# A change to a kernel

A Trainium2 kernel in raw Bass. Each change is traced through the code before it is run; then its result is given, and at the end why.

## The inputs

From the reference program:

~~~python
kernel_name = 'mk_decoder_postln_d1_seqx_r8_cc8c5e'
~~~

The reference program's inputs, by name, type and shape:

~~~text
x: float32 [32, 64, 256]
ctx_2048: float32 [32, 64, 256]
L0_attn_w_project: float32 [768, 256]
L0_attn_w_out: float32 [256, 256]
L0_xattn_Wq: float32 [64, 64]
L0_xattn_bq: float32 [64]
L0_xattn_Wk: float32 [64, 64]
L0_xattn_bk: float32 [64]
L0_xattn_Wv: float32 [64, 64]
L0_xattn_bv: float32 [64]
L0_xattn_Wo: float32 [64, 64]
L0_xattn_bo: float32 [64]
L0_ffn_w1: float32 [1024, 256]
L0_ffn_b1: float32 [1024]
L0_ffn_ln_g: float32 [1024]
L0_ffn_ln_b: float32 [1024]
L0_ffn_w2: float32 [256, 1024]
L0_ffn_b2: float32 [256]
~~~

## The kernel

This version passes the check below. Parts that the changes do not touch are left out, as marked.

~~~python
import itertools
from contextlib import ExitStack
import numpy as np
import concourse.bass as bass
from concourse import mybir
ALU = mybir.AluOpType
ACT = mybir.ActivationFunctionType
AXL = mybir.AxisListType
F32 = mybir.dt.float32
BF16 = mybir.dt.bfloat16
F16 = mybir.dt.float16
P = 128
D = 256
NPAIR = 16
SEQ = 64
SH, SD = 16, 16
XH, XC = 8, 8
INNER = 1024
# ... lines 19 to 31 left out
class Pair:
    def __init__(self, turn, off):
# ... lines 34 to 36 left out
        self.uses = turn + off // 2
        self.ring, self.rounds = off % 3, off // 3
# ... lines 39 to 43 left out
        self.sem, self.steps = sem, steps
    def at(self, pair, step):
        return self.steps * pair.v + step
def build_layer(nc, x, xT, ctx, wpT, woT, xW, xB, rows, w1T, w2T, attn_tables, rotary_tables, out):
    with ExitStack() as outer:
        es = outer
        def sb(name, shape, dt=F32):
            return es.enter_context(nc.sbuf_tensor(name, shape, dt))
        def bank(name, dt=F32):
            return es.enter_context(nc.psum_tensor(name, [P, 2048 // (4 if dt == F32 else 2)], dt))
        def sem(name):
            return es.enter_context(nc.semaphore(name))
# ... lines 56 to 60 left out
        ident, mask = att_tab[:, 0:P], att_tab[:, P:P + SEQ]
# ... lines 62 to 75 left out
        gam, bet, b1r = (row_tab[:, D + INNER * k:D + INNER * (k + 1)] for k in range(3))
# ... lines 77 to 83 left out
        halves = sb("halves", [P, NPAIR])
# ... lines 85 to 104 left out
        GROUPS = (slice(0, NPAIR - 4), slice(NPAIR - 4, NPAIR - 2), slice(NPAIR - 2, NPAIR - 1), slice(NPAIR - 1, NPAIR))
        BATCHES = (slice(0, 4), slice(4, 8), slice(8, 12), slice(12, 14), slice(14, 15), slice(15, 16))
# ... lines 107 to 175 left out
        ROWS_PIECE = (D + 3 * INNER) // 4
# ... lines 177 to 179 left out
        def wait(eng, ev, pair, step):
            eng.wait_ge(ev.sem, ev.at(pair, step))
# ... lines 182 to 187 left out
        def has(pair, back):
            return not isinstance(pair.v, int) or pair.v >= back
        def tile_at(i, n):
            return i.plus(n // 16), n % 16
        def u_transpose(pe, i, ps):
            wait(pe, u_sb, i, 1)
            for u in range(2):
                for b in range(2):
                    q = 2 * u + b
                    last = nc.tensor.transpose(ps[:, P * q:P * q + P], US[:, b, P * u:P * u + P], ident)
            last.then_inc(ut_ps.sem, 1)
        def att_transpose(pe, i, ps):
            wait(pe, u_nrm, i, 2)
            for u in range(2):
                last = nc.tensor.transpose(ps[:, P * u:P * u + P], AN[:, u].rearrange("p b c -> p (b c)"), ident)
# ... lines 203 to 206 left out
        def at_copy(act, i, g):
            wait(act, at_ps, i, 1)
            if has(i, 1):
                wait(act, xo_ps, i.plus(-1), 1)
            nc.scalar.activation(AT[:, :], g_b[g][:, 0:D], ACT.Identity, bias=xb["v"]).then_inc(at_sb.sem, 1)
        def square_sum(act, i):
            wait(act, ln2, i, 7)
            if has(i, 1):
# ... lines 215 to 217 left out
        def u_norm(dve, i, g):
            wait(dve, ut_ps, i, 1)
            sums = g_b[g][:, :].rearrange("p (n c) -> p n c", c=2 * XC)
            if has(i, 1):
# ... lines 222 to 225 left out
            nc.vector.tensor_tensor(AN[:].rearrange("p u b (h c) -> p (u b h) c", c=XC), sums[:, :, 0:XC],
                                    RD[:].unsqueeze(2).broadcast_to([P, 32, XC]), ALU.mult).then_inc(u_nrm.sem, 1)
        def norm2_stats(dve, i, g):
            wait(dve, xo_ps, i, 1)
            if has(i, 1):
                wait(dve, ln2, i.plus(-1), 7)
            wait(dve, ln1, i, 7)
            nc.vector.scalar_tensor_tensor(out=Y2[:].unsqueeze(1), in0=g_b[g][:, 0:D].unsqueeze(1), scalar=xb["o"],
                                           in1=XALL[:, bass.ds(i.v, 1), :], op0=ALU.add, op1=ALU.add).then_inc(ln2.sem, 1)
# ... lines 235 to 245 left out
        def rstd(pool, ev, i, mv, rs):
            wait(pool, ev, i, 3)
            nc.gpsimd.tensor_tensor(rs[:, 0:1], mv[:, 1:2], epsc[:], ALU.add).then_inc(ev.sem, 1)
            wait(pool, ev, i, 4)
            nc.gpsimd.tensor_tensor(rs[:, 1:2], rs[:, 0:1], half[:], ALU.pow).then_inc(ev.sem, 1)
            wait(pool, ev, i, 5)
            nc.gpsimd.tensor_scalar(rs[:, 2:3], mv[:, 0:1], rs[:, 1:2], -1.0, ALU.mult, ALU.mult).then_inc(ev.sem, 1)
        def mean_square(dve, n):
            c = GROUPS[n]
            dve.wait_ge(s_sq, c.stop)
            nc.vector.tensor_scalar(sumsq[:, c], sumsq[:, c], 1.0 / D, EPS, ALU.mult, ALU.add).then_inc(s_pow, 1)
        def mean_power(pool, n):
            c = GROUPS[n]
            pool.wait_ge(s_pow, 2 * n + 1)
            nc.gpsimd.tensor_tensor(rms[:, c], sumsq[:, c], halves[:, c], ALU.pow).then_inc(s_pow, 1)
        def factors(dve, n):
# ... lines 262 to 266 left out
            link(nc.vector.tensor_tensor(ceil1[:, c], amax[:, c], rms[:, c], ALU.mult), 1)
            link(nc.vector.tensor_scalar(ceil1[:, c], ceil1[:, c], 1e-5, None, ALU.max), 2)
            link(nc.vector.reciprocal(inv1[:, c], ceil1[:, c]), 3)
            link(nc.vector.scalar_tensor_tensor(out=mul1[:, c], in0=inv1[:, c], scalar=127.0, in1=rms[:, c],
                                                op0=ALU.mult, op1=ALU.mult), 4)
            link(nc.vector.tensor_scalar(deq1[:, c], ceil1[:, c], wmean[:, 0:1], 1.0 / 127.0, ALU.mult, ALU.mult), 5)
# ... lines 273 to 280 left out
        def quantise(pool, v):
# ... lines 282 to 284 left out
            nc.gpsimd.tensor_scalar(QB[:, v % 8, :], XALL[:, v, :], mul1[:, v:v + 1], ROUND16,
                                    ALU.mult, ALU.add).then_inc(qb.sem, 1)
        def add_row(pool, v):
            wait(pool, qb, Pair(0, v), 1)
            pool.wait_ge(ld_rows, 16 * 4)
            nc.gpsimd.tensor_tensor(XALL[:, v, :], XALL[:, v, :], b2r, ALU.add).then_inc(xb2.sem, 1)
# ... lines 291 to 311 left out
        def _(sp):
            def load_x(a):
                if has(a, 2):
                    wait(sp, ln1, a.plus(-2), 1)
                sp.dma_start(X[:, a.p, :], x[bass.ds(a.v, 1)].rearrange("o p d -> (o p) d")).then_inc(ld_x[a.p], 16)
            def load_xT(a):
                if has(a, 2):
# ... lines 319 to 321 left out
            def load_c(j):
                if has(j, 4):
# ... lines 324 to 326 left out
            def store_parts(n, j):
                if has(j, 2):
                    sp.wait_ge(expand[n][j.plus(-2).ring], NEXPAND * (j.plus(-2).rounds + 1))
                wait(sp, split[n], j, 5)
                dst = parts_hbm[n][j.p].rearrange("t r x -> r t x")
                for slots, parts in (((0, 2), (0, 2)), ((2, 4), (1, 3))) if n == "q" else (((0, 3), (0, 3)), ((3, 4), (1, 2))):
                    sp.dma_start(dst[:, slice(*slots)], part[n][:, slice(*parts)]).then_inc(stored[n][j.p], 16)
            def expand_rows(n, j):
                if has(j, 3):
                    wait(sp, e_ps, j.plus(-3), 16)
                elif n == "k":
                    sp.wait_ge(s_pad[j.ring], 2)
                sp.wait_ge(stored[n][j.p], NSTORE * (j.uses + 1))
                dst = {"q": QA, "k": KA}[n]
                for e in range(2):
                    src = parts_hbm[n][j.p].rearrange("t (e c w) x -> e c t (w x)", e=2, c=XC)[e]
                    first = src[:, 0:1].broadcast_to([XC, 3, 2 * HH * D]) if n == "q" else src[:, 0:3]
                    for g, group in enumerate((first, src[:, 1:4])):
                        low = HALF * e + 3 * XC * g
                        sp.dma_start(dst[low:low + 3 * XC, 2 * j.ring:2 * j.ring + 2].rearrange("p b h x -> p (b h x)"),
                                     group).then_inc(expand[n][j.ring], 16)
            def cross_values(a):
                if has(a, 1):
                    wait(sp, ao_ps, a.plus(-1), 1)
                wait(sp, vs_sb, a, 1)
                for b in range(2):
                    src, dst = slice(SEQ * b, SEQ * b + SEQ), slice(SEQ - SEQ * b, 2 * SEQ - SEQ * b)
# ... lines 354 to 363 left out
            def load_rows(n):
                cols = slice(ROWS_PIECE * n, ROWS_PIECE * (n + 1))
                sp.dma_start(row_tab[:, cols], rows.rearrange("(a n) -> a n", a=1)[:, cols].broadcast_to([P, ROWS_PIECE])).then_inc(ld_rows, 16)
            def max_rows(i, b):
                wait(sp, mt_sb, i, 2 * b + 2)
                for m in range(2):
                    sp.dma_start(QA[ROW_M + m:ROW_M + m + HALF + 1:HALF, 2 * i.ring + b].rearrange("e h (u t) -> e (h u) t", u=2),
                                 MR[32 * m:32 * m + 16, :]).then_inc(mrow[i.ring][b], 16)
# ... lines 372 to 428 left out
        def _(pe):
# ... lines 430 to 435 left out
            def qk_proj(a, bank):
                pe.wait_ge(ld_xT[a.p], 16 * (a.uses + 1))
# ... lines 438 to 443 left out
            def v_proj(a, bank):
                pe.wait_ge(ld_xT[a.p], 16 * (a.uses + 1))
# ... lines 446 to 449 left out
            def scores(a):
                banks = [use(g_b[r], sc_sub, a, 4 - r) for r in range(2)]
                for r in range(2):
                    rows = slice(HALF * r, HALF * r + HALF)
# ... lines 454 to 464 left out
            def transpose_p(a):
                wait(pe, s_norm, a, 1)
                for g in range(2):
                    ps = use(g_b[2 - g], pt_sb, a, g + 1)
                    for j in range(4):
                        h = 2 * (4 * g + j)
                        last = nc.tensor.transpose(ps[:, P * j:P * j + P],
                                                   SP[:, h:h + 2, :].rearrange("p h s -> p (h s)"), ident)
# ... lines 473 to 509 left out
            def max_ready(i, n):
                if n == 0:
                    pe.wait_ge(expand["q"][i.ring], NEXPAND * (i.rounds + 1))
                    pe.wait_ge(expand["k"][i.ring], NEXPAND * (i.rounds + 1))
                if has(i, 1) or n >= 2:
                    pe.wait_ge(mx_red.sem, 16 * i.v + n - 1)
            def max_head(i, n, k):
                b, u, q, low = n // 8, (n // 4) % 2, (n % 4) // 2, HALF * (1 - n % 2)
                h = 2 * q + k
                m = nc.tensor.matmul(mx_b[n % 2][:, D * k:D * k + D],
                                     QA[low:low + K_MAX, 2 * i.ring + b, h, P * u:P * u + P],
                                     KA[low:low + K_MAX, 2 * i.ring + b, h, :], start=True, stop=True)
# ... lines 522 to 527 left out
            def max_transpose(i, b, g):
                ps = use(g_b[g], mt_sb, i, 2 * b + 2)
                wait(pe, mx_red, i, 8 * b + 8)
                nc.tensor.matmul(ps[0:16, 0:P], MX[:, b].rearrange("p e h u -> p (e h u)"), ident,
                                 start=True, stop=True).then_inc(mt_ps.sem, 1)
            def exp_ready(i, n):
                b = n // 8
                if n % 8 == 0:
                    pe.wait_ge(mrow[i.ring][b], NMROW * (i.rounds + 1))
                if has(i, 1) or n >= 2:
                    pe.wait_ge(e_sb.sem, 16 * i.v + n - 1)
            def exp_head(i, n, k):
                b, s4, sc, low = n // 8, (n // 4) % 2, (n // 2) % 2, HALF * (n % 2)
                h = 2 * s4 + k
                m = nc.tensor.matmul(e_b[n % 2][:, D * k:D * k + D],
                                     KA[low:low + K_EXP, 2 * i.ring + b, h, P * sc:P * sc + P],
                                     QA[low:low + K_EXP, 2 * i.ring + b, h, :], start=True, stop=True)
                if k == 1:
                    m.then_inc(e_ps.sem, 1)
            def pv_quad(i, m):
                b, s4, sc = m // 4, (m // 2) % 2, m % 2
                if m % 4 == 0:
                    wait(pe, xv_sb, i, 1)
                    if b == 0 and has(i, 1):
# ... lines 552 to 633 left out
            def idle_products(n):
                for _ in range(n):
# ... lines 636 to 673 left out
        def _(act):
            def qk_copy(a, bank):
                wait(act, qk_ps, a, 1)
                if has(a, 1):
# ... lines 678 to 681 left out
            def v_copy(a, bank):
                wait(act, vs_ps, a, 1)
                if has(a, 1):
# ... lines 685 to 687 left out
                for b in range(2):
                    rows = slice(SEQ * b, SEQ * b + SEQ)
# ... lines 690 to 696 left out
            def pt_copy(a):
                for g in range(2):
                    wait(act, pt_ps, a, g + 1)
                    if has(a, 1):
# ... lines 701 to 703 left out
            def ao_copy(a):
                wait(act, ao_ps, a, 1)
                if has(a, 1):
                    wait(act, op_ps, a.plus(-1), 1)
                nc.scalar.activation(AO[:].rearrange("p c t -> p (c t)"), g_b[2][:, 0:D], ACT.Copy).then_inc(ao_sb.sem, 1)
            def mt_copy(i, b, g):
                wait(act, mt_ps, i, b + 1)
                before = i.plus(b - 1)
                if b == 1 or has(i, 1):
                    act.wait_ge(mrow[before.ring][1 - b], NMROW * (before.rounds + 1))
                nc.scalar.activation(MR[0:16, :], g_b[g][0:16, 0:P], ACT.Copy, scale=-1.0).then_inc(mt_sb.sem, 1)
            def exp_tile(i, n):
                wait(act, e_ps, i, n + 1)
                if has(i, 1) or n >= 4:
# ... lines 718 to 720 left out
            def u_copy(i):
                wait(act, pv, i, 8)
                if has(i, 1):
# ... lines 724 to 728 left out
            def xv_copy(v):
                wait(act, xv_ps, v, 1)
                if has(v, 2):
# ... lines 732 to 812 left out
        def k_mask(eng, ops, a, c, ev):
            wait(eng, qk_sb, a, 1)
            if has(a, 1):
                wait(eng, sc_ps, a.plus(-1), 1)
            ops.tensor_tensor(KM[:, c], QK[:, 2 + c, :].unsqueeze(1).broadcast_to([P, 4, P]),
                      kmask.unsqueeze(2).broadcast_to([P, 4, P]), ALU.mult).then_inc(ev[c].sem, 1)
# ... lines 819 to 822 left out
        def self_norm(eng, ops, a):
            wait(eng, s_sum, a, 2)
            ops.tensor_tensor(SP[:], SP[:], srec[:].unsqueeze(2).broadcast_to([P, SH, SEQ]),
                              ALU.mult).then_inc(s_norm.sem, 1)
        def split_parts(eng, ops, n, j):
# ... lines 828 to 830 left out
            ops.tensor_tensor(full[n][:], a, b, ALU.add).then_inc(ev.sem, 1)
            if has(j, 1):
                eng.wait_ge(stored[n][1 - j.p], NSTORE * (j.plus(-1).uses + 1))
            s0, s1, s2 = PART_SLOT[n]
            ops.tensor_tensor(part[n][:, s0, :], a, b, ALU.add).then_inc(ev.sem, 1)
# ... lines 836 to 842 left out
        def _(dve):
# ... lines 844 to 849 left out
            def minus_max(a, r):
                wait(dve, sc_sub, a, 2 - r)
                if r == 1 and has(a, 1):
# ... lines 853 to 857 left out
            def self_sum(a):
                wait(dve, s_exp, a, 2)
                if has(a, 1):
                    wait(dve, s_norm, a.plus(-1), 1)
                nc.vector.tensor_reduce(ssum[:], SP[:], AXL.X, ALU.add).then_inc(s_sum.sem, 1)
                wait(dve, s_sum, a, 1)
                nc.vector.reciprocal(srec[:], ssum[:]).then_inc(s_sum.sem, 1)
            def norm1_stats(a):
                wait(dve, op_ps, a, 1)
                dve.wait_ge(ld_x[a.p], 16 * (a.uses + 1))
                if has(a, 1):
                    wait(dve, ln1, a.plus(-1), 7)
                nc.vector.tensor_tensor(Y1[:], g_b[1][:, 0:D], X[:, a.p, :], ALU.add).then_inc(ln1.sem, 1)
# ... lines 871 to 874 left out
            def rotate(n, bank, j):
                wait(dve, ro_ps[n], j, 1)
                if has(j, 1):
                    wait(dve, split[n], j.plus(-1), 2)
                for m, tab in ((0, cos), (1, sin)):
                    nc.vector.scalar_tensor_tensor(out=rot[n][:, m, :], in0=bank[:, D * m:D * m + D],
                                                   scalar=xb[n + "AB"[m]], in1=tab[:],
                                                   op0=ALU.add, op1=ALU.mult).then_inc(ro_sb[n].sem, 1)
            def max_tile(i, n):
                b, u, q, e = n // 8, (n // 4) % 2, (n % 4) // 2, 1 - n % 2
                wait(dve, mx_ps, i, n + 1)
                if n % 8 == 0 and has(i, 1):
# ... lines 887 to 890 left out
            def mt_low(i, b, g):
                wait(dve, mt_sb, i, 2 * b + 1)
                nc.vector.scalar_tensor_tensor(out=MR[32:48, :], in0=g_b[g][0:16, 0:P], scalar=-1.0, in1=MR[0:16, :],
                                               op0=ALU.mult, op1=ALU.subtract).then_inc(mt_sb.sem, 1)
            def weight_clip(n, step):
                w, q, k, c = WEIGHTS[n]
                cols = slice(512 * c, 512 * c + 512)
                if step == 0:
                    dve.wait_ge(s_wround, n + 1)
                    nc.vector.tensor_scalar(w[:, cols], w[:, cols], ROUND, 1.0, ALU.subtract, ALU.min).then_inc(s_wclip, 1)
                else:
                    dve.wait_ge(s_wclip, 4 * (n // 2) + n % 2 + 1)
                    nc.vector.tensor_scalar(q[:].rearrange("p k n -> p (k n)")[:, cols], w[:, cols],
                                            -1.0, None, ALU.max).then_inc(s_wclip, 1)
            def early_bias(v):
                wait(dve, f_ps, Pair(0, v), 1)
                dve.wait_ge(ld_rows, 16 * 4)
                for c in range(2):
                    cols = slice(512 * c, 512 * c + 512)
                    nc.vector.scalar_tensor_tensor(out=HLO[:, v, cols], in0=mx_b[c][:, :], scalar=deq1[:, v:v + 1],
                                                   in1=b1r[:, cols], op0=ALU.mult, op1=ALU.add).then_inc(f_sb, 1)
            def weight_scale():
                dve.wait_ge(s_wtot, 1)
                nc.vector.tensor_reduce(wtot[:], g_b[2][:, 0:8].rearrange("p (k c) -> p k c", k=2), AXL.X, ALU.add).then_inc(s_wq, 1)
                dve.wait_ge(s_wq, 1)
                nc.vector.tensor_scalar(wmean[:], wtot[:], 1.0 / (D * INNER), 1e-5, ALU.mult, ALU.max).then_inc(s_wq, 1)
# ... lines 917 to 919 left out
            for r in range(2):
                own = slice(HALF * r, HALF * r + HALF)
                nc.vector.tensor_copy(identb[own, :].rearrange("p (b t) -> p b t", b=2),
                                      ident[own, own].unsqueeze(1).broadcast_to([HALF, 2, HALF])).then_inc(s_tab, 1)
# ... lines 924 to 968 left out
            def prologue():
# ... lines 970 to 978 left out
                nc.vector.tensor_copy(identh[:], ident).then_inc(s_tab, 1)
# ... lines 980 to 997 left out
        def _(pool):
# ... lines 999 to 1003 left out
            for t, v in ((ones, 1.0), (halves, -0.5), (rnd, ROUND), (rnd16, ROUND16), (nrnd16, -OFF16)):
# ... lines 1005 to 1016 left out
                    k_mask(pool, nc.gpsimd, p1, c, km)
                wait(pool, km[1], p1, 1)
                ones_rows(nc.gpsimd, 2)
                pool.wait_ge(s_pad[2], 2)
                rstd(pool, ln1, p0, mv1, rs1)
                self_norm(pool, nc.gpsimd, p1)
                for c in range(2):
                    k_mask(pool, nc.gpsimd, p2, c, km)
                split_parts(pool, nc.gpsimd, "k", p1)
            def row_parts(steps):
                mid, low, own = slice(32, 64), slice(64, 96), slice(0, 96)
                for k in steps:
                    if k > 0:
                        pool.wait_ge(s_bp, k)
                    if k == 0:
                        ins = nc.gpsimd.memset(sel[:], 0.0)
                    elif k < 4:
                        ins = nc.gpsimd.memset(sel[32 * (k - 1):32 * (k - 1) + 1], 1.0)
                    elif k == 4:
                        pool.wait_ge(ld_rows, 16 * 4)
                        ins = nc.gpsimd.tensor_copy(BP[own], bet[own])
                    elif k == 5:
                        ins = nc.gpsimd.tensor_tensor(BR[own], bet[own], BP[own], ALU.subtract)
                    elif k == 6:
                        ins = nc.gpsimd.tensor_copy(BP[mid], BR[mid])
                    elif k == 7:
                        ins = nc.gpsimd.tensor_copy(BP[low], BR[low])
                    elif k == 8:
                        ins = nc.gpsimd.tensor_tensor(BR[low], BR[low], BP[low], ALU.subtract)
                    else:
                        ins = nc.gpsimd.tensor_copy(BP[low], BR[low])
                    ins.then_inc(s_bp, 1)
                pool.wait_ge(s_bp, steps.stop)
            def body(i):
                prev, j, a = i.plus(-1), i.plus(2), i.plus(3)
                if real(j):
                    rstd(pool, ln1, j, mv1, rs1)
                if fresh(a):
                    for c in range(2):
                        k_mask(pool, nc.gpsimd, a, c, km)
                if i.v in (NPAIR - 3, NPAIR - 1):
                    mean_power(pool, i.v // (NPAIR - 1))
                if real(j):
                    split_parts(pool, nc.gpsimd, "q", j)
                if i.v in (10, 11, 12):
                    wait(pool, split["q"], j, 5)
                    row_parts((range(0, 5), range(5, 8), range(8, 10))[i.v - 10])
                if real(a):
                    self_norm(pool, nc.gpsimd, a)
                for v in {NPAIR - 3: range(0, 6), NPAIR - 2: range(8, 12)}.get(i.v, ()):
                    quantise(pool, v)
                if i.v == NPAIR - 2:
                    for v in range(0, 4):
                        add_row(pool, v)
                if real(prev):
                    rstd(pool, ln2, prev, mv2, rs2)
                for v in {NPAIR - 3: range(6, 8), NPAIR - 1: range(12, 14)}.get(i.v, ()):
                    quantise(pool, v)
                if i.v == NPAIR - 2:
                    for v in range(4, 12):
                        add_row(pool, v)
                if real(a):
                    split_parts(pool, nc.gpsimd, "k", a)
            prologue()
            bodies(pool, body)
        phase_a.close()
        g_b.pop()
        es = outer
        HHI = sb("HHI", [P, NPAIR - EARLY, INNER])
        SQ = sb("SQ", [P, INNER])
        Q2 = sb("Q2", [P, 2, INNER])
        Q2T = sb("Q2T", [P, 2, 8, P], BF16)
        sth, nmh = sb("sth", [P, 2, 12]), sb("nmh", [P, 2, 1])
        sc = sb("sc", [P, NPAIR, 8])
        Z, stz, nmz = sb("Z", [P, 3, D]), sb("stz", [P, 2, 6]), sb("nmz", [P, 2, 1])
        base, root = sb("base", [P, 2, 3]), sb("root", [P, 4, 3])
        O = sb("O", [P, 2, D])
        silu = event("silu")
        gelu, hn, shift = event("gelu"), event("hn", 3), event("shift")
        SPLIT = 384
        s_dg, s_low = event("s_dg"), event("s_low")
        zs, zg, n_ps, ymax, sqr = event("zs"), event("zg"), event("n_ps"), event("ymax"), event("sqr")
        mom, DG = sb("mom", [P, 2, 6]), sb("DG", [P, 2, P])
        eps3, s_eps = sb("eps3", [P, 3]), sem("s_eps")
        s_base, s_root, fac = sem("s_base"), sem("s_root"), event("fac", 4)
        qd, q2_ps, q2_sb, z_ps = event("qd"), event("q2_ps"), event("q2_sb"), event("z_ps")
        zn, zshift, on = event("zn", 3), event("zshift"), event("on")
        st_o = [sem(f"st_o{p}") for p in range(2)]
        b1_banks = outer.enter_context(ExitStack())
        es = b1_banks
        t_b = [bank(f"t_b{n}", F16) for n in range(2)]
        f_b = [es.enter_context(nc.psum_tensor(f"f_b{n}", [P, INNER], F32)) for n in range(2)]
        b1_banks.close()
        es = outer
        tail_banks.close()
        n_b = [es.enter_context(nc.psum_tensor(f"n_b{n}", [P, INNER], F32)) for n in range(3)]
        r_b, z_b = bank("r_b", F16), bank("z_b")
        block = es.enter_context(nc.Block())
        last = Pair(0, NPAIR - 1)
        TURNS2 = NPAIR + 8
        def row_h(i):
            return HLO[:, i.v, :] if i.v < EARLY else HHI[:, i.v - EARLY, :]
# ... lines 1119 to 1125 stand in the diff
            def first_value(v):
                act.wait_ge(f_sb, f_done(v))
                i = Pair(0, v)
                nc.scalar.activation(row_h(i), row_h(i), ACT.Silu).then_inc(silu.sem, 1)
            def second_values(t):
                if i := pair_at(t, 4):
                    wait(act, ymax, i, 1)
                    if has(i, 1):
                        wait(act, sqr, i.plus(-1), 1)
                    nc.scalar.activation(SQ[:], n_b[i.ring][:, :], ACT.Square, scale=INNER ** -0.5,
                                         accum_out=mom[:, t % 2, 3:4]).then_inc(sqr.sem, 1)
                j = pair_at(t, 5)
                if j:
                    wait(act, fac, j, 3)
                    if has(j, 2):
                        wait(act, q2_ps, j.plus(-2), 1)
                    nc.scalar.activation(Q2[:, j.p, :], n_b[j.ring][:, :], ACT.Copy, bias=ROUND16,
                                         scale=sc[:, j.v, 6:7]).then_inc(qd.sem, 1)
                if (i := pair_at(t, 2)) and i.v != NPAIR - 1:
                    wait(act, shift, i, 1)
                    nc.scalar.activation(row_h(i)[:, SPLIT:], row_h(i)[:, SPLIT:], ACT.Identity, bias=nmh[:, i.p, 0:1],
                                         scale=root[:, (i.v + LAG_G) % 4, 0:1]).then_inc(zs.sem, 1)
                if i := pair_at(t, 0):
                    wait(act, silu, i, 1)
                    nc.scalar.activation(row_h(i), row_h(i), ACT.Gelu).then_inc(gelu.sem, 1)
                if j:
                    wait(act, q2_ps, j, 1)
                    if has(j, 2):
                        wait(act, z_ps, j.plus(-2), 1)
                    nc.scalar.activation(Q2T[:, j.p].rearrange("p k t -> p (k t)"), r_b[:, :],
                                         ACT.Copy, bias=-OFF16).then_inc(q2_sb.sem, 1)
            for v in range(NPAIR):
                first_value(v)
                if v == 0:
                    at_copy(act, last, 0)
                if v == 1:
                    numbers_copy(act, 3, t_b[0])
                if v == 4:
                    norm2(act, last)
                    square_sum(act, last)
                if v == 7:
                    numbers_copy(act, 4, t_b[1])
                if v == 11:
                    numbers_copy(act, 5, t_b[0])
            for t in range(TURNS2):
                second_values(t)
        @block.gpsimd
        def _(pool):
            def power(t, cols, lags):
                if not any(pair_at(t, lag) for lag in lags):
                    pool.sem_inc(s_root, 1)
                    return
                if LAG_G in lags and (i := pair_at(t, LAG_G)):
                    wait(pool, hn, i, 3)
                if LAG_N in lags and (i := pair_at(t, LAG_N)):
                    wait(pool, sqr, i, 1)
                if LAG_Z in lags and (i := pair_at(t, LAG_Z)):
                    wait(pool, zn, i, 3)
                nc.gpsimd.tensor_tensor(base[:, t % 2, cols], mom[:, t % 2, 1::2][:, cols], eps3[:, cols], ALU.add).then_inc(s_eps, 1)
# ... lines 1185 to 1211 stand in the diff
            add_row(pool, 12)
            add_row(pool, 13)
            rstd(pool, ln2, last, mv2, rs2)
            quantise(pool, 14)
            mean_power(pool, 3)
            add_row(pool, 14)
            quantise(pool, 15)
            add_row(pool, 15)
            for t in range(TURNS2):
                turn(t)
        @block.tensor
        def _(pe):
            def first_product(v):
                i = Pair(0, v)
                pe.wait_ge(s_tsb, batch_of(v) + 1)
                if v - 2 >= EARLY:
                    pe.wait_ge(f_sb, f_done(v - 2))
                for c in range(2):
                    m = first_half(pe, v, c, f_b[i.p][:, 512 * c:512 * c + 512])
                m.then_inc(f_ps.sem, 1)
            def row_sum(i):
                if has(i, 3):
                    wait(pe, qd, i.plus(-3), 1)
                for c in range(2):
                    nc.tensor.matmul(n_b[i.ring][:, 512 * c:512 * c + 512], sel[:], BP[:, 512 * c:512 * c + 512],
                                     start=True, stop=False)
            def row_product(i):
                wait(pe, s_low, i, 1)
                wait(pe, s_dg, i, 1)
                if i.v != NPAIR - 1:
                    wait(pe, zg, i, 1)
                low = INNER if i.v == NPAIR - 1 else SPLIT
                for c in range(2):
                    for stat, cols in ((DG[:, i.p, :], slice(512 * c, min(512 * c + 512, low))),
                                       (ident, slice(max(512 * c, low), 512 * c + 512))):
                        if cols.start < cols.stop:
                            m = nc.tensor.matmul(n_b[i.ring][:, cols], stat, row_h(i)[:, cols], start=False,
                                                 stop=cols.stop == 512 * c + 512)
                m.then_inc(n_ps.sem, 1)
            def numbers(j):
                wait(pe, qd, j, 1)
                if has(j, 1):
                    wait(pe, q2_sb, j.plus(-1), 1)
                for k in range(8):
                    m = nc.tensor.transpose(r_b[:, P * k:P * k + P], low_half(Q2[:, j.p, P * k:P * k + P]), identh[:])
                m.then_inc(q2_ps.sem, 1)
            def second_product(j):
                wait(pe, q2_sb, j, 1)
                if has(j, 1):
                    wait(pe, zn, j.plus(-1), 1)
                for k in range(8):
                    m = nc.tensor.matmul(z_b[:, 0:D], Q2T[:, j.p, k, :], w2q[:, k, :], start=k == 0, stop=k == 7)
                m.then_inc(z_ps.sem, 1)
            u_transpose(pe, last, g_b[1])
            for v in range(EARLY, NPAIR):
                first_product(v)
                if v == EARLY:
                    numbers_transpose(pe, 3, t_b[0])
                    att_transpose(pe, last, g_b[0])
                if v == EARLY + 1:
                    x_out_proj(pe, last, g_b[1])
                if v == EARLY + 4:
                    numbers_transpose(pe, 4, t_b[1])
# ... lines 1275 to 1290 stand in the diff
            def first_bias(v):
                i = Pair(0, v)
                wait(dve, f_ps, i, 1)
                nc.vector.scalar_tensor_tensor(out=row_h(i), in0=f_b[i.p][:], scalar=deq1[:, v:v + 1],
                                               in1=b1r, op0=ALU.mult, op1=ALU.add).then_inc(f_sb, 1)
            def row_ceiling(f, prev):
                nc.vector.tensor_scalar(sc[:, f.v, 4:5], sc[:, f.v, 1:2], prev[:, 1:2], 1e-5,
                                        ALU.mult, ALU.max).then_inc(fac.sem, 1)
            def row_inverse(f):
                wait(dve, fac, f, 1)
                nc.vector.reciprocal(sc[:, f.v, 5:6], sc[:, f.v, 4:5]).then_inc(fac.sem, 1)
            def row_factors(f, prev):
                wait(dve, fac, f, 2)
                nc.vector.tensor_scalar(sc[:, f.v, 6:7], sc[:, f.v, 5:6], prev[:, 1:2], 127.0,
                                        ALU.mult, ALU.mult).then_inc(fac.sem, 1)
                nc.vector.tensor_scalar(sc[:, f.v, 7:8], sc[:, f.v, 4:5], wmean[:, 1:2], 1.0 / 127.0,
                                        ALU.mult, ALU.mult).then_inc(fac.sem, 1)
            def lower_columns(g, t):
                low = INNER if g.v == NPAIR - 1 else SPLIT
                nc.vector.scalar_tensor_tensor(out=row_h(g)[:, 0:low], in0=row_h(g)[:, 0:low], scalar=mom[:, (t - 1) % 2, 0:1],
                                               in1=gam[:, 0:low], op0=ALU.subtract, op1=ALU.mult).then_inc(s_low.sem, 1)
            def shift_h(g, t, prev):
                if has(g, 2):
                    wait(dve, zs, g.plus(-2), 1)
                nc.vector.tensor_scalar(nmh[:, g.p, 0:1], mom[:, (t - 1) % 2, 0:1], prev[:, 0:1], -1.0,
                                        ALU.mult, ALU.mult).then_inc(shift.sem, 1)
            def shift_z(o, t, prev):
                if has(o, 2):
                    wait(dve, on, o.plus(-2), 1)
                nc.vector.tensor_scalar(nmz[:, o.p, 0:1], mom[:, (t - 1) % 2, 4:5], prev[:, 2:3], -1.0,
                                        ALU.mult, ALU.mult).then_inc(zshift.sem, 1)
            def row_max_abs(j):
                wait(dve, n_ps, j, 1)
                nc.vector.tensor_reduce(sc[:, j.v, 1:2], n_b[j.ring][:, :], AXL.X, ALU.max,
                                        apply_absolute_value=True).then_inc(ymax.sem, 1)
            def z_sum(z):
                wait(dve, z_ps, z, 1)
                wait(dve, xb2, z, 1)
                if has(z, 3):
                    wait(dve, on, z.plus(-3), 1)
                nc.vector.scalar_tensor_tensor(out=Z[:, z.ring, :], in0=z_b[:, 0:D], scalar=sc[:, z.v, 7:8],
                                               in1=XALL[:, z.v, :], op0=ALU.mult, op1=ALU.add).then_inc(zn.sem, 1)
            def z_stats(z):
                wait(dve, zn, z, 1)
                nc.vector.bn_stats(stz[:, z.p, :], Z[:, z.ring, :]).then_inc(zn.sem, 1)
            def z_moments(z, t):
                wait(dve, zn, z, 2)
                nc.vector.bn_aggr(mom[:, t % 2, 4:6], stz[:, z.p, :]).then_inc(zn.sem, 1)
            def turn(t):
                i, j, z = pair_at(t, LAG_G), pair_at(t, 3), pair_at(t, LAG_Z)
                if t > LAG_G:
                    dve.wait_ge(s_root, ROOTS[t - 1])
                f, g, o = pair_at(t, LAG_N + 1), pair_at(t, LAG_G + 1), pair_at(t, LAG_Z + 1)
                prev = root[:, (t - 1) % 4, :]
                if f:
                    row_ceiling(f, prev)
                if g and g.v != NPAIR - 1:
                    shift_h(g, t, prev)
                if f:
                    row_inverse(f)
                if o:
                    shift_z(o, t, prev)
                if f:
                    row_factors(f, prev)
                if i:
                    wait(dve, gelu, i, 1)
                    for c in range(2):
                        nc.vector.bn_stats(sth[:, i.p, 6 * c:6 * c + 6], row_h(i)[:, 512 * c:512 * c + 512]).then_inc(hn.sem, 1)
                if z:
                    z_sum(z)
                if i:
                    wait(dve, hn, i, 2)
                    nc.vector.bn_aggr(mom[:, t % 2, 0:2], sth[:, i.p, :]).then_inc(hn.sem, 1)
                if z:
                    z_stats(z)
                    z_moments(z, t)
                if g:
                    lower_columns(g, t)
                if j:
                    row_max_abs(j)
            def drain(t):
                j, z, prev = pair_at(t, 3), pair_at(t, LAG_Z), root[:, (t - 1) % 4, :]
                dve.wait_ge(s_root, ROOTS[t - 1] - int(t > DRAIN))
                if f := pair_at(t, LAG_N + 1):
# ... lines 1375 to 1389 stand in the diff
            for v in range(EARLY, NPAIR):
                first_bias(v)
                if v == EARLY + 1:
                    norm2_stats(dve, last, 1)
                if v == EARLY + 3:
                    factors(dve, 2)
                    norm2_max(dve, last)
                if v == EARLY + 4:
                    mean_square(dve, 3)
                if v == EARLY + 6:
                    factors(dve, 3)
            for t in range(TURNS2):
                (turn if t < DRAIN else drain)(t)
        @block.sync
        def _(sp):
            for n in range(NPAIR):
                j = Pair(0, n)
                wait(sp, on, j, 1)
                sp.dma_start(out[j.v], O[:, j.p, :]).then_inc(st_o[j.p], 16)
            for p in range(2):
                sp.wait_ge(st_o[p], 16 * (NPAIR // 2))
def kernel(x, ctx_2048, L0_attn_w_project, L0_attn_w_out, L0_xattn_Wq, L0_xattn_bq, L0_xattn_Wk, L0_xattn_bk,
           L0_xattn_Wv, L0_xattn_bv, L0_xattn_Wo, L0_xattn_bo, L0_ffn_w1, L0_ffn_b1, L0_ffn_ln_g, L0_ffn_ln_b,
           L0_ffn_w2, L0_ffn_b2):
    import concourse.bacc as bacc
    from concourse.bass_utils import run_bass_kernel_spmd
    def flat(a):
        return np.ascontiguousarray(np.asarray(a))
    x = np.asarray(x)
    def by_parity(c):
        return c.reshape(HH, 2, XC).transpose(1, 2, 0).reshape(-1)
    chan = np.arange(XH * XC).reshape(XH, XC)
    plain = by_parity(chan)
    swap = by_parity(chan.reshape(XH, 2, XC // 2)[:, ::-1].reshape(XH, XC))
    inv_freq = (np.float32(1.0) / np.float32(10000.0) ** (np.arange(0, XC, 2, dtype=np.float32) / np.float32(XC)))
    angle = np.arange(D, dtype=np.float32)[:, None] * inv_freq[None, :].astype(np.float32)
    angle = np.concatenate([angle, angle], axis=-1).T
    sign = np.where(np.arange(XC) < XC // 2, -1.0, 1.0).astype(np.float32)[:, None]
    cos = np.tile(np.repeat(np.cos(angle), 2 * HH, axis=0), (2, 1))
    sin = np.tile(np.repeat(np.sin(angle) * sign, 2 * HH, axis=0), (2, 1))
    mask = np.where(np.arange(SEQ)[None, :] > (np.arange(P) % SEQ)[:, None], MASK, 0.0)
    kmask = (np.arange(P)[:, None] % HALF) // SD == np.arange(4)[None, :]
    weights = {"qA": np.asarray(L0_xattn_Wq)[plain], "qB": np.asarray(L0_xattn_Wq)[swap],
               "kA": np.asarray(L0_xattn_Wk)[plain], "kB": np.asarray(L0_xattn_Wk)[swap],
               "v": np.asarray(L0_xattn_Wv), "o": np.asarray(L0_xattn_Wo)}
    biases = {"qA": np.asarray(L0_xattn_bq)[plain], "qB": np.asarray(L0_xattn_bq)[swap],
              "kA": np.asarray(L0_xattn_bk)[plain], "kB": np.asarray(L0_xattn_bk)[swap],
              "v": np.asarray(L0_xattn_bv), "o": np.asarray(L0_xattn_bo)}
    split = np.arange(2 * XC * 2 * HH).reshape(2 * XC, 2, HH).transpose(1, 0, 2).reshape(2, 64)
    packed = np.arange(64).reshape(2, HH, XC).transpose(1, 0, 2).reshape(-1)
    cross_w, cross_b = np.zeros((P, len(XW), P), np.float32), np.zeros((P, len(XBIAS)), np.float32)
    for b in range(2):
        own = np.arange(64 * b, 64 * b + 64)
        for k, n in enumerate(XW):
            cross_w[64 * b:64 * b + 64, k, split[b] if n in ROTATED else own] = weights[n].T[packed] if n == "o" else weights[n].T
        for k, n in enumerate(XBIAS):
            cross_b[split[b] if n in ROTATED else own, k] = biases[n][packed] if n == "v" else biases[n]
    arrays = {
        "x": flat(x).reshape(NPAIR, P, D),
        "xT": flat(x.reshape(NPAIR, P, 2, P).transpose(0, 3, 2, 1)),
        "ctx": flat(ctx_2048).reshape(NPAIR, P, D),
        "wpT": flat(np.asarray(L0_attn_w_project).T), "woT": flat(np.asarray(L0_attn_w_out).T),
        "xW": cross_w, "xB": cross_b,
        "rows": flat(np.concatenate([np.asarray(v) for v in (L0_ffn_b2, L0_ffn_ln_g, L0_ffn_ln_b, L0_ffn_b1)])),
        "w1T": flat(np.asarray(L0_ffn_w1).T), "w2T": flat(np.asarray(L0_ffn_w2).T),
        "attn_tables": np.concatenate([np.eye(P), mask, kmask], axis=1).astype(np.float32),
        "rotary_tables": np.stack([cos, sin], axis=1).astype(np.float32),
    }
    nc = bacc.Bacc("TRN2", target_bir_lowering=False, num_devices=1)
    aps = {n: nc.dram_tensor("in_" + n, a.shape, mybir.dt.from_np(a.dtype), kind="ExternalInput").ap()
           for n, a in arrays.items()}
    aps["out"] = nc.dram_tensor("out_y", (NPAIR, P, D), F32, kind="ExternalOutput").ap()
    build_layer(nc, **aps)
    result = run_bass_kernel_spmd(nc, [{"in_" + n: a for n, a in arrays.items()}], core_ids=[0])
    return result.results[0]["out_y"].reshape(x.shape)
~~~

## The check

Each version is built for the chip and then run in the instruction-level simulator with its race detector on. The run must end, and the outputs must be finite and agree with the reference within bounds. A version can fail by a data race, a semaphore race, a deadlock, NaN or inf, wrong values, a read of memory that it has not written, or a refusal by the build. The simulator fills memory that was never written with NaN and refuses most reads of bytes that still belong to an earlier tile. The race detector takes semaphore waits and drains, with what follows from them, as order. Queue order serves between TensorE's matmuls and transposes, except in the row-tile case below; on another engine it does not order a compute instruction's write after an earlier compute instruction's read, whatever the distance. It also counts as data races, when nothing orders them, two engines on one PSUM bank and 32-partition quadrant, reads included; two matmuls from different row tiles of one tiling mode into one bank and quadrant; and two Pool instructions in which different Q7 cores both read or both write the same 16 partitions, the cores being counted from each operand's start partition. A wait on an engine's compute instruction covers its earlier compute instructions. Most reads of SBUF or PSUM bytes last written under another tensor's name are refused, padding included.

## Change 1, to the kernel above

~~~diff
--- before.py
+++ after.py
@@ -1119,7 +1119,8 @@
         def pair_at(t, lag):
             return Pair(0, t - lag) if 0 <= t - lag < NPAIR else None
         LAG_G, LAG_N, LAG_Z = 1, 4, 6
-        DRAIN = NPAIR + LAG_G + 1
+        DRAIN = NPAIR + LAG_G
+        FILL = 4
         ROOTS = list(itertools.accumulate(1 if t < DRAIN else 2 for t in range(TURNS2)))
         @block.scalar
         def _(act):
@@ -1185,27 +1186,35 @@
                 powers.append(t)
                 pool.wait_ge(s_eps, len(powers))
                 nc.gpsimd.tensor_tensor(root[:, t % 4, cols], base[:, t % 2, cols], halves[:, cols], ALU.pow).then_inc(s_root, 1)
+            def row_out(z):
+                wait(pool, zshift, z, 1)
+                if has(z, 2):
+                    pool.wait_ge(st_o[z.p], 16 * z.uses)
+                nc.gpsimd.tensor_scalar(O[:, z.p, :], Z[:, z.ring, :], root[:, (z.v + LAG_Z) % 4, 2:3], nmz[:, z.p, 0:1],
+                                        ALU.mult, ALU.add).then_inc(on.sem, 1)
+            def upper_product(i):
+                wait(pool, zs, i, 1)
+                nc.gpsimd.tensor_tensor(row_h(i)[:, SPLIT:], row_h(i)[:, SPLIT:], gam[:, SPLIT:], ALU.mult).then_inc(zg.sem, 1)
             def turn(t):
-                if z := pair_at(t, LAG_Z + 1):
-                    wait(pool, zshift, z, 1)
-                    if has(z, 2):
-                        pool.wait_ge(st_o[z.p], 16 * z.uses)
-                    nc.gpsimd.tensor_scalar(O[:, z.p, :], Z[:, z.ring, :], root[:, (z.v + LAG_Z) % 4, 2:3], nmz[:, z.p, 0:1],
-                                            ALU.mult, ALU.add).then_inc(on.sem, 1)
-                i = pair_at(t, 2)
+                z, i = pair_at(t, LAG_Z + 1), pair_at(t, 2)
+                if z and t < DRAIN:
+                    row_out(z)
                 if i:
                     pool.wait_ge(s_root, ROOTS[t - 1])
                     if has(i, 2):
                         wait(pool, n_ps, i.plus(-2), 1)
                     nc.gpsimd.tensor_scalar(DG[:, i.p, :], ident, root[:, (t - 1) % 4, 0:1], None, ALU.mult).then_inc(s_dg.sem, 1)
+                if i and t < FILL:
+                    upper_product(i)
                 if t >= DRAIN:
                     power(t, slice(1, 2), (LAG_N,))
+                    if z:
+                        row_out(z)
                     power(t, slice(2, 3), (LAG_Z,))
                 else:
                     power(t, slice(0, 3), (LAG_G, LAG_N, LAG_Z))
-                if i and i.v != NPAIR - 1:
-                    wait(pool, zs, i, 1)
-                    nc.gpsimd.tensor_tensor(row_h(i)[:, SPLIT:], row_h(i)[:, SPLIT:], gam[:, SPLIT:], ALU.mult).then_inc(zg.sem, 1)
+                if i and i.v != NPAIR - 1 and t >= FILL:
+                    upper_product(i)
             powers = []
             nc.gpsimd.memset(eps3[:], EPS).then_inc(s_base, 1)
             mean_power(pool, 2)
@@ -1275,16 +1284,27 @@
                 if v == NPAIR - 4:
                     pe.wait_ge(s_tsb, 4)
                     numbers_transpose(pe, 5, t_b[0])
+            def idle_sums(n):
+                for _ in range(n):
+                    nc.tensor.matmul(n_b[1][:, 0:512], ident, gam[:, 0:512], start=True, stop=True)
             pe.wait_ge(s_bp, NBP)
             for t in range(TURNS2):
                 i = pair_at(t, 3)
                 if i:
                     row_sum(i)
+                if i and i.v == 0:
+                    idle_sums(9)
+                if t >= NPAIR + 4:
+                    idle_sums(1)
+                if i and i.v == NPAIR - 1:
+                    row_product(i)
                 if j := pair_at(t, 6):
                     second_product(j)
-                if i:
+                if i and i.v != NPAIR - 1:
                     row_product(i)
                 if j := pair_at(t, 5):
+                    if t >= NPAIR + 3:
+                        idle_sums(1)
                     numbers(j)
         @block.vector
         def _(dve):
@@ -1375,15 +1395,19 @@
                     row_ceiling(f, prev)
                     row_inverse(f)
                     row_factors(f, prev)
-                if j:
-                    row_max_abs(j)
+                if g := pair_at(t, LAG_G + 1):
+                    lower_columns(g, t)
                 if o := pair_at(t, LAG_Z + 1):
                     dve.wait_ge(s_root, ROOTS[t - 1])
                     shift_z(o, t, prev)
+                if j and j.v == NPAIR - 1:
+                    row_max_abs(j)
                 if z:
                     z_sum(z)
                     z_stats(z)
                     z_moments(z, t)
+                if j and j.v != NPAIR - 1:
+                    row_max_abs(j)
             nc.vector.memset(mom[:], 1.0).then_inc(s_base, 1)
             mean_square(dve, 2)
             u_norm(dve, last, 1)
~~~

### Trace

1. Hunks in order.
 - Constants: `DRAIN` goes from 18 to 17 and `FILL = 4` is new. `ROOTS` shifts from t=17 on, so `ROOTS[16]`=17, `[17]`=19, `[18]`=21, `[19]`=23, `[20]`=25.
 - Pool: `row_out` and `upper_product` become functions. For t≥17 `row_out` sits between the two `power` calls. For t<4 `upper_product` comes before `power`. Touched: `O`, `Z`, `root`, `base`, `s_root`, `zshift`, `zs`, `zg`.
 - TensorE: `idle_sums` writes `n_b[1][:, 0:512]`. `row_product(15)` moves ahead of `second_product`.
 - VectorE `drain`: `lower_columns` is added, and `row_max_abs` moves after the z work except for pair 15.

2. Does `idle_sums(9)` at t=3 write a bank that is still being read? `n_b[1]` first carries a result for pair 1, whose `row_sum` at t=4 has `start=True` and overwrites. The block's earlier readers used `t_b`, `f_b` and `g_b`; the exact bank placement partly rests on left-out lines. If `g_b` takes two banks, `t_b` two and `f_b` four, `n_b[1]` lies over `t_b`. The last `t_b` transpose is batch 5, and `first_product(15)` waits `s_tsb` for `batch_of(15) + 1`, which appears to stand for that batch's copy. Operands: `ident` and `gam` are fp32 in SBUF, with 512 output columns in one bank. `gam` is loaded: `row_parts` step 4 waits `ld_rows` 64, and TensorE waits `s_bp` for `NBP`. No fault is shown.

3. The late idle products run at t=19 (before `numbers(14)`), twice at t=20, then at t=21 to 23. The last pair in ring 1 is 13 (1, 4, 7, 10, 13). Its readers are `row_max_abs(13)`, the Square and the Q2 activation. `numbers(13)` at t=18 waits `qd(13)`. That follows `fac(13)`, which follows `sqr` through Pool and `ymax`. All readers are covered, and nothing reads ring 1 later.

4. VectorE at t=17 now runs `drain`. `pair_at(17,1)` is None, so no gelu work is lost, and pair 15 needs no `shift_h`. `lower_columns(15,17)` reads `mom[:,0,0:1]`, written at t=16. The wait `s_root` ≥ 17 covers it, because `power(16)` waited `hn(15)` at 3. `row_factors(12)` and `shift_z(10)` use `root[:,0]` from t=16, also covered.

5. Does the reordering deadlock? At t=18 TensorE does `row_sum(15)`, which waits `qd(12)` (ScalarE t=17, from `row_factors(12)`). Then comes `row_product(15)`, which waits `s_low(15)` (VectorE t=17) and `s_dg(15)` (Pool t=17), and then `second_product(12)`. VectorE at t=18 takes `row_max_abs(15)` and then `z_sum(12)`, the same order. At t=17 TensorE does `second_product(11)` and then `row_product(14)`; VectorE takes `z_sum(11)` and then `row_max_abs(14)`. No cycle.

6. Pool at t=17: `DG(15)` waits `s_root` 17. `power(17,1:2)` waits `sqr(13)` and brings `s_root` to 18. `row_out(10)` waits `zshift(10)`, which VectorE reaches on 17. `power(17,2:3)` waits `zn(11)` and brings it to 19. VectorE at t=18 waits 18, then 19. The counts agree.

7. FILL: at t=2 `upper_product(0)` waits `zs(0)`, which needs `shift(0)` early in VectorE's turn 2, and that needs only `ROOTS[1]`. At t=3 pair 1 goes the same way. No cycle, and pairs 2 to 14 use the later branch once each.

8. Is `base` rewritten over a pending read? At t=19 `base[:,1,1:2]` is written; its earlier reader is the power at t=17. `row_out(11)` at t=18 waited `zshift(11)`, which VectorE issues after `s_root` ≥ 19. That covers both powers of t=17. At t=18 the wait for 17 made in turn 17 covers the power of t=16. `root[:, t%4, 1:2]` has its last VectorE reader in turn t-3, covered by `row_out` of the previous turn. These close.

9. What of the empty `power` calls, `pool.sem_inc(s_root, 1)`? At t=20 `pair_at(20,4)` would be pair 16, so it is None and `power(20, slice(1,2), ...)` takes that branch. In the old order `row_out(13)` came first and waited `zshift(13)`, which VectorE issues only after `dve.wait_ge(s_root, ROOTS[t - 1])`. So every power of t=19 had finished before the bare increment. In the new order the bare increment follows directly on `power(19,2:3)`'s last instruction, `...halves[:, cols], ALU.pow).then_inc(s_root, 1)`. No Pool wait lies between: `i` is None at t=20 and `row_out` comes afterwards.

10. Counts there: the powers of t=19 should give 22 and 23, and the bare increment 24. `drain(20)` waits `ROOTS[19] - 1` = 22, then `ROOTS[19]` = 23 before `shift_z(13)`, which reads `root[:, 3, 2:3]`. If the bare increment lands while the last pow of t=19 is in flight, the sum is 22 + 1 = 23 without that pow, so the wait for 23 can be met by a different increment. The PSUM page of the Trainium skill says that a semaphore operation runs on the sequencer, which waits for earlier instructions to be dispatched, not completed. Its increment is therefore no completion signal.

11. Does anything else hold `shift_z(13)` back? Its remaining wait is `on` of pair 11, which says nothing of the pow for pair 13. The value it needs is that pow's output, so a data race would follow as well. The same shape returns at t=21: the bare increment follows the pow of t=20 (which should bring 25), while `drain(21)` waits 25. At t=22 and t=23 both powers are empty; t=22's first bare increment follows the pow of t=21 likewise.

12. Weighing: the idle products, the pair-15 reorder and the earlier drain close on `qd(13)`, `s_low`, `s_dg` and `s_root`. The exposed place is Pool at t=20, where moving `row_out` removed the wait that kept the bare `sem_inc` behind the last pow. The forecast is a semaphore race on `s_root`, met at VectorE's wait for 23. The doubt is whether the detector counts a bare increment as ordered after the same queue's earlier instruction.

Verdict before the run: it fails with a semaphore race (chance of passing: 30 in 100).

### Result

The version failed with a semaphore race.

~~~text
SemaphoreRace: DVE (I-9844) waits for semaphore $213 s_root >= 23, which can be met by Pool (I-8776) (incremented it to 23) and also by Pool (I-8777) (incremented it to 24): on hardware the wait may pass after either.
~~~

## Trying a fix

Steps 9 and 10 found this fault: VectorE's wait for 23 belongs to `drain(20)`; Pool I-8776 is the last pow of t=19, and I-8777 the bare `pool.sem_inc(s_root, 1)` of t=20. Pool must wait for `ROOTS[t - 1]` before it, likewise at t=21 and t=22.

~~~diff
--- before.py
+++ after.py
@@ -1208,4 +1208,6 @@
                     upper_product(i)
                 if t >= DRAIN:
+                    if not pair_at(t, LAG_N):
+                        pool.wait_ge(s_root, ROOTS[t - 1])
                     power(t, slice(1, 2), (LAG_N,))
                     if z:
~~~

At t=20 Pool waits for 23, exactly the increments issued before, so 24 follows all that VectorE's wait for 23 counts. At t=21 to t=23 the waits are 25, 27 and 29, also already issued, so no deadlock arises. The second call's bare increments at t=22 and t=23 follow only a bare increment or `row_out`, as before the change. The remaining doubt is a data race that this message hid, perhaps around the idle products' bank. Chance of passing: 86 in 100.

The patched version passed the check.

The run confirms that the waits clear the race and that the data race feared behind it is not reported; it was not run on a chip. The patch cures the fault: the bare increments at t=20, 21 and 22 now follow the completed pows. What it gives up is Pool's running ahead of those pows; every move of change 1 stays. The wait at t=23, where every increment of `s_root` since the wait at t=22 is bare, is spare.

## Why change 1 failed

The deciding rule is the checker's: an increment that a wait does not count, and that can meet it in place of one that it counts, must be ordered after that wait or after the increments that the wait counts. In change 1 the bare increment to 24 was ordered neither after VectorE's wait for 23 nor after the pow to 23. In the earlier kernel the bare increment stood behind `row_out(13)`, whose wait on `zshift` followed VectorE's wait for all of turn 19's powers.

On a chip the result could be wrong (not run): the Trainium skill's PSUM page says a sequencer's semaphore operation waits only for dispatch, so `shift_z(13)` could read `root[:, 3, 2:3]` still holding turn 15's value.

The trace in hindsight. The forecast before the first run was right, and steps 9 and 10 decided it.

Step 11's further places hold by the code, though no run tested them alone: bare increments to 26 and 28 follow the pows to 25 and 27, which `drain(21)` and `drain(22)` wait for. The patched version guards both. Step 12's doubt, whether the detector takes Pool queue order as enough for a bare increment, is settled: it does not. Step 2 rested partly on left-out lines about bank placement; the patched version keeps the idle products as they were and passed.

To carry over. When a bare semaphore increment stands in for missing work on a counted semaphore, check, for each wait that does not count it, that it is still ordered after that wait or after the completed increments that the wait counts. Queue order behind an engine instruction gives neither, and moving a block that holds a wait can remove the order.
